# A change to a kernel

A Trainium2 kernel in raw Bass. Each change is traced through the code before it is run; then its result is given, and at the end why.

## The inputs

From the reference program:

~~~python
kernel_name = 'mk_dlrm_tower_d1_rec_r8_c2f529'
~~~

The reference program's inputs, by name, type and shape:

~~~text
dense_ctx: float32 [512, 16]
ids: int32 [512, 39]
tbl_0: float32 [12500, 32]
tbl_1: float32 [12500, 32]
tbl_2: float32 [12500, 32]
tbl_3: float32 [1000, 32]
tbl_4: float32 [1250, 32]
tbl_5: float32 [1000, 32]
tbl_6: float32 [125000, 32]
tbl_7: float32 [1000, 32]
tbl_8: float32 [12500, 32]
tbl_9: float32 [12500, 32]
tbl_10: float32 [125000, 32]
tbl_11: float32 [1000, 32]
tbl_12: float32 [125000, 32]
tbl_13: float32 [12500, 32]
tbl_14: float32 [125000, 32]
tbl_15: float32 [12500, 32]
tbl_16: float32 [12500, 32]
tbl_17: float32 [125000, 32]
tbl_18: float32 [1250, 32]
tbl_19: float32 [1250, 32]
tbl_20: float32 [12500, 32]
tbl_21: float32 [125000, 32]
tbl_22: float32 [1000, 32]
tbl_23: float32 [1000, 32]
tbl_24: float32 [1250, 32]
tbl_25: float32 [1250, 32]
tbl_26: float32 [12500, 32]
tbl_27: float32 [1250, 32]
tbl_28: float32 [1000, 32]
tbl_29: float32 [1250, 32]
tbl_30: float32 [1250, 32]
tbl_31: float32 [1000, 32]
tbl_32: float32 [12500, 32]
tbl_33: float32 [12500, 32]
tbl_34: float32 [12500, 32]
tbl_35: float32 [1000, 32]
tbl_36: float32 [1250, 32]
tbl_37: float32 [1000, 32]
tbl_38: float32 [12500, 32]
W_top1: float32 [416, 512]
b_top1: float32 [512]
W_top2: float32 [512, 256]
b_top2: float32 [256]
W_top3: float32 [256, 1]
L0_rec_W0: float32 [1521, 200]
L0_rec_W1: float32 [3900, 200]
L0_rec_W2: float32 [3900, 200]
L0_rec_b0: float32 [200]
L0_rec_b1: float32 [200]
L0_rec_b2: float32 [200]
~~~

## The kernel

This version passes the check below. Lines that stand in the diff are not repeated here, as marked.

~~~python
from contextlib import ExitStack
import concourse.bass as bass
from concourse import mybir
F32 = mybir.dt.float32
F32R = mybir.dt.float32r
I32 = mybir.dt.int32
U32 = mybir.dt.uint32
ALU = mybir.AluOpType
ACT = mybir.ActivationFunctionType
AX = mybir.AxisListType
BATCH, FIELDS, DIM = 512, 39, 32
HIDDEN, MIX = 100, 200
CONTEXT, TOP1, TOP2 = 16, 512, 256
P = 128
GROUPS, FIELD_TILES = 5, 8
LANES, HIDDEN_TILES = 25, 4
ROWS = GROUPS * LANES
CHUNK_BATCH = 8
CHUNK = CHUNK_BATCH * DIM
CHUNKS = BATCH // CHUNK_BATCH
BLOCKS = CHUNK // P
GATHERS = 3
GATHER = FIELDS * CHUNK_BATCH // GATHERS
assert GATHER * GATHERS == FIELDS * CHUNK_BATCH and GATHER <= P
UNIT = 4
UNITS_OF_LAYER = [FIELD_TILES // UNIT, FIELD_TILES * HIDDEN_TILES // UNIT, FIELD_TILES * HIDDEN_TILES // UNIT]
UNITS_PER_STEP = sum(UNITS_OF_LAYER)
PASSES_PER_STEP = 3
WHOLE = {1: 3}
# ... lines 30 to 36 stand in the diff
NUMBER = {p: n for n, p in enumerate(ORDER)}
# ... lines 38 to 55 stand in the diff
    def whole(self, n):
        return WHOLE.get(self.layer) == n
    def split(self, n, fixed=False):
        first = IS_WHOLE[:FIRST_UNIT[self.layer, self.like] + n].count(False)
        return first if self.fixed or fixed else self.chunk * SPLIT_PER_STEP + (first - self.like * SPLIT_PER_STEP)
    def slot(self, n):
        return self.split(n, fixed=True) % SLOTS
    def before_in_slot(self, n):
        unit = FIRST_UNIT[self.layer, self.like] + n
        same = [u for u in range(unit) if IS_WHOLE[u] == self.whole(n)]
        places = 1 if self.whole(n) else SLOTS
# ... lines 67 to 96 stand in the diff
            like = LOOP_FIRST + s
            run(Segment(step_passes(c + s, like), step_passes(c + s - 1, like - 1), Pass(1, c + s + 1, like + 1)))
    last = CHUNKS - 1
    run(Segment([Pass(1, last), Pass(2, last - 1), Pass(2, last)], step_passes(last - 1, last - 1)))
def pair_runs():
    runs = []
    for g in range(GROUPS):
        for lane in range(3 * FIELD_TILES):
            field = FIELD_TILES * ((g + lane // FIELD_TILES) % GROUPS) + lane % FIELD_TILES
            p = g * LANES + lane
            if field >= FIELDS:
                continue
            if runs and runs[-1][0] + runs[-1][2] == p and runs[-1][1] + runs[-1][2] == field:
                runs[-1][2] += 1
            else:
# ... lines 112 to 132 stand in the diff
        def sb(stack, name, shape, dt=F32):
            return stack.enter_context(nc.sbuf_tensor(name, shape, dt))
        def sem(name):
            return whole.enter_context(nc.semaphore(name))
        x_rows = nc.dram_tensor("x_rows", (CHUNKS, FIELDS, CHUNK), F32, kind="Internal").ap()
        w = [sb(whole, f"w{layer}_split", [P, (UNITS_OF_LAYER[layer] - (layer in WHOLE)) * UNIT, 2, MIX], F32R)
             for layer in range(3)]
        w_whole = sb(whole, "w_whole", [P, len(WHOLE), UNIT, MIX])
        mixed = sb(whole, "mixed", [P, 4, BATCH])
        sums = sb(whole, "sums", [P, 4, CHUNK_BATCH])
        hidden_bias = sb(whole, "hidden_bias", [P, 2, HIDDEN_TILES])
        direct_bias = sb(whole, "direct_bias", [P, 4])
        top1_bias = sb(whole, "top1_bias", [P, TOP1 // P])
        top2_bias = sb(whole, "top2_bias", [P, TOP2 // P])
        ident = sb(whole, "ident", [P, P])
        all_ids = sb(whole, "all_ids", [P, CHUNKS, GATHERS], I32)
        first_rows = sb(whole, "first_rows", [P, GATHERS], I32)
        rows_now = sb(whole, "rows_now", [P, GATHERS], I32)
        gathered = sb(whole, "gathered", [P, GATHERS, DIM])
        with ExitStack() as main:
            fields = [None] * SLOTS
            fields[1] = sb(main, "fields1", [P, FIELD_TILES, CHUNK])
            hidden1 = sb(main, "hidden1", [P, HIDDEN_TILES, CHUNK])
            fields[0] = sb(main, "fields0", [P, FIELD_TILES, CHUNK])
            pair = sb(main, "pair", [P, CHUNK])
            z = [sb(main, f"z{n}", [P, UNIT, CHUNK]) for n in range(SLOTS)]
            z_hi = [sb(main, f"z_hi{n}", [P, UNIT, CHUNK], F32R) for n in range(SLOTS)]
            z_lo = [sb(main, f"z_lo{n}", [P, UNIT, CHUNK], F32R) for n in range(SLOTS)]
            z_whole = sb(main, "z_whole", [P, UNIT, CHUNK])
            cross = sb(main, "cross", [P, BLOCKS, MIX])
            total = sb(main, "total", [P, BLOCKS, MIX])
# ... lines 164 to 170 stand in the diff
        top1 = sb(closing, "top1", [P, 4, TOP1])
        top1_context = sb(closing, "top1_context", [P, TOP1])
        context = sb(closing, "context", [P, BATCH])
        top2 = sb(closing, "top2", [P, TOP1 // P, TOP2])
        top3 = sb(closing, "top3", [P, TOP2 // P])
        t1 = sb(closing, "t1", [P, TOP1 // P, BATCH])
        t2 = sb(closing, "t2", [P, TOP2 // P, BATCH])
# ... lines 178 to 184 stand in the diff
        w_lo_made = sem("w_lo_made")
        small_loaded = sem("small_loaded")
        ids_loaded = sem("ids_loaded")
        padding_zero = sem("padding_zero")
        rows_made = sem("rows_made")
        rows_gathered = sem("rows_gathered")
        rows_stored = sem("rows_stored")
        fields_loaded = sem("fields_loaded")
        pair_loaded = sem("pair_loaded")
        products_made = sem("products_made")
        hi_made = sem("hi_made")
        lo_made = sem("lo_made")
        units_mixed = sem("units_mixed")
        cross_copied = sem("cross_copied")
        totals_made = sem("totals_made")
        totals_spread = sem("totals_spread")
        passes_turned = sem("passes_turned")
# ... lines 202 to 208 stand in the diff
        waits_passed = {"sp": sem("sp_waits_passed"), "pool": sem("pool_waits_passed")}
        block = whole.enter_context(nc.Block())
        def wait_alone(engine, name, semaphore, count):
            engine.wait_ge(semaphore, count)
# ... lines 213 to 222 stand in the diff
                wait_alone(sp, "sp", rows_stored, c * 16 + 16)
                for g in range(GROUPS):
                    n = min(FIELD_TILES, FIELDS - FIELD_TILES * g)
                    rows = x_rows[bass.ds(c, 1), FIELD_TILES * g:FIELD_TILES * g + n, :]
                    sp.dma_start(fields[like % SLOTS][LANES * g:LANES * (g + 1), 0:n, :],
                                 rows.to_broadcast([LANES, n, CHUNK])).then_inc(fields_loaded, 16)
                for p, f, n in PAIR_RUNS:
                    sp.dma_start(pair[p:p + n, :],
                                 x_rows[bass.ds(c, 1), f:f + n, :].rearrange("c f s -> (c f) s")
                                 ).then_inc(pair_loaded, 16)
            def store_sums(p):
# ... lines 234 to 262 stand in the diff
                        last_user = Pass(0, 1) if p.fixed and p.chunk == 1 else Pass(2, p.chunk - 2, p.like - 2)
                        wait_alone(sp, "sp", products_made, last_user.unit(last_user.units))
# ... lines 265 to 276 stand in the diff
            sp.dma_start(out, y_row[0:1, :]).then_inc(y_stored, 16)
            sp.wait_ge(y_stored, 16)
        @block.gpsimd
        def _(pool):
            pool.wait_ge(ids_loaded, 32)
            with pool.Fori(0, CHUNKS) as c:
                pool.tensor_tensor(rows_now[0:GATHER, :],
                                   all_ids[0:GATHER, bass.ds(c, 1), :].rearrange("p c q -> p (c q)"),
                                   first_rows[0:GATHER, :], ALU.add).then_inc(rows_made, 1)
                wait_alone(pool, "pool", rows_made, c + 1)
                for q in range(GATHERS):
                    pool.indirect_dma_start(
                        out=gathered[0:GATHER, q, :], out_offset=None, in_=table,
                        in_offset=bass.IndirectOffsetOnAxis(ap=rows_now[0:GATHER, q:q + 1].bitcast(U32), axis=0),
                    ).then_inc(rows_gathered, 16)
                wait_alone(pool, "pool", rows_gathered, c * (16 * GATHERS) + 16 * GATHERS)
                pool.dma_start(x_rows[bass.ds(c, 1), :, :].rearrange("c f (b d) -> (c f b) d", d=DIM)
                               .rearrange("(q p) d -> p q d", p=GATHER),
                               gathered[0:GATHER]).then_inc(rows_stored, 16)
                wait_alone(pool, "pool", rows_stored, c * 16 + 16)
        @block.scalar
        def _(act):
            act.dma_start(all_ids[0:GATHER], ids).then_inc(ids_loaded, 16)
# ... lines 300 to 312 stand in the diff
                if p.before_in_slot(n) is not None:
                    act.wait_ge(units_mixed, p.before_in_slot(n))
                act.activation(z_hi[p.slot(n)][0:ROWS], z[p.slot(n)][0:ROWS], ACT.Copy).then_inc(hi_made, 1)
            def copy_cross(p):
                act.wait_ge(units_mixed, p.unit(p.units))
                act.activation(cross[:], mix[p.bank][:, :, MIX:2 * MIX], ACT.Copy).then_inc(cross_copied, 1)
            def spread_total(p):
                act.wait_ge(totals_made, p.number() + 1)
                for b in range(BLOCKS):
                    lanes = total[:, b, 0:HIDDEN].rearrange("p (j l) -> p j l", j=HIDDEN_TILES).unsqueeze(2)
                    last = act.activation(spread[:, b].rearrange("p j (g l) -> p j g l", g=GROUPS),
                                          lanes.to_broadcast([P, HIDDEN_TILES, GROUPS, LANES]), ACT.Copy)
                last.then_inc(totals_spread, 1)
# ... lines 326 to 334 stand in the diff
                turned = turned_direct(p)
                for half, k in enumerate(range(rows.start, rows.stop)):
                    last = act.activation(turned[:, half], turned[:, half], ACT.Relu,
# ... lines 338 to 344 stand in the diff
                        copy_cross(ended[ADD])
                    if SPREAD in ended and ended[SPREAD].layer < 2:
# ... lines 347 to 387 stand in the diff
                    if n == 0:
                        dve.wait_ge(pair_loaded, p.chunk * (16 * len(PAIR_RUNS)) + 16 * len(PAIR_RUNS))
                        dve.wait_ge(fields_loaded, p.chunk * (16 * GROUPS) + 16 * GROUPS)
                    other = pair[0:ROWS, :]
# ... lines 392 to 398 stand in the diff
                elif not p.fixed or p.split(n) >= SLOTS:
                    dve.wait_ge(lo_made, p.split(n) + 1 - SLOTS)
                place = z_whole if p.whole(n) else z[p.slot(n)]
                dve.tensor_tensor(place[0:ROWS], fields[p.like % SLOTS][0:ROWS, i:i + UNIT, :],
                                  other.unsqueeze(1).to_broadcast([ROWS, UNIT, CHUNK]),
                                  ALU.mult).then_inc(products_made, 1)
            def make_lo(p, n):
                dve.wait_ge(hi_made, p.split(n) + 1)
                if p.before_in_slot(n) is not None:
                    dve.wait_ge(units_mixed, p.before_in_slot(n))
                dve.tensor_tensor(z_lo[p.slot(n)][0:ROWS], z[p.slot(n)][0:ROWS],
                                  z_hi[p.slot(n)][0:ROWS].bitcast(F32), ALU.subtract).then_inc(lo_made, 1)
            def add_cross(p):
                dve.wait_ge(cross_copied, p.number() + 1)
                if not p.fixed or p.number() > 0:
                    dve.wait_ge(passes_turned, p.number())
                dve.tensor_tensor(total[:], mix[p.bank][:, :, 0:MIX], cross[:], ALU.add).then_inc(totals_made, 1)
            def sum_columns(p):
                dve.wait_ge(passes_activated, p.number() + 1)
                if not p.fixed or p.chunk > 0:
                    dve.wait_ge(sums_stored[p.layer], p.chunk * 16)
                dve.tensor_reduce(sums[0:HIDDEN, direct_rows(p.layer), :],
                                  turned_direct(p).rearrange("p h (b d) -> p h b d", d=DIM),
                                  AX.X, ALU.add).then_inc(passes_summed, 1)
# ... lines 423 to 429 stand in the diff
                        add_cross(ended[ADD])
                    if SUM in ended:
# ... lines 432 to 454 stand in the diff
                        pe.wait_ge(whole_loaded, 16 * len(WHOLE))
                    for k in range(UNIT):
                        for b in range(BLOCKS):
                            mm = pe.matmul(mix[p.bank][:, b, 0:MIX], z_whole[0:ROWS, k, P * b:P * (b + 1)],
                                           w_whole[0:ROWS, list(WHOLE).index(p.layer), k, :], start=False,
# ... lines 460 to 473 stand in the diff
                mm.then_inc(units_mixed, 1)
            def hidden_passes(p):
                before = sum(q[0] < 2 for q in ORDER[:NUMBER[p.layer, p.like]])
                return before if p.fixed else p.chunk * 2 + (before - 2 * p.like)
            def turn(p):
                if p.layer < 2:
# ... lines 480 to 485 stand in the diff
                            at = CHUNK * (j % 2) + P * b
                            pe.transpose(mix[p.bank][0:ROWS, j // 2, at:at + P], spread[:, b, j, :], ident[:])
                    halves = range(2) if p.layer == 2 else (1,)
                    for h, half in enumerate(halves):
                        last = pe.transpose(turned_direct(p)[:, h, P * b:P * (b + 1)],
# ... lines 491 to 524 stand in the diff
    def given(name):
        return np.asarray(inputs[name])
    tables = [given(f"tbl_{f}") for f in range(FIELDS)]
    starts = np.cumsum([0] + [t.shape[0] for t in tables[:-1]]).astype(np.int32)
    by_row = np.repeat(starts, CHUNK_BATCH).reshape(GATHERS, GATHER)
    by_chunk = given("ids").reshape(CHUNKS, CHUNK_BATCH, FIELDS).transpose(0, 2, 1).reshape(CHUNKS, GATHERS, GATHER)
    arrays = {
        "table": np.concatenate(tables),
        "dense_t": np.ascontiguousarray(given("dense_ctx").T),
        "ids": np.ascontiguousarray(by_chunk.transpose(2, 0, 1)),
        "table_start": np.ascontiguousarray(by_row.T),
# ... lines 536 to 542 stand in the diff
        for turn in range(3):
            other = (g + turn) % GROUPS
# ... lines 545 to 560 stand in the diff
    arrays["bias_direct"] = np.ascontiguousarray(
        np.stack([biases[0][HIDDEN:], biases[1][HIDDEN:], biases[2][:HIDDEN], biases[2][HIDDEN:]], axis=1))
    arrays["w_top1"] = given("W_top1")
    arrays["b_top1"] = np.ascontiguousarray(given("b_top1").reshape(TOP1 // P, P).T)
    arrays["w_top2"] = given("W_top2")
    arrays["b_top2"] = np.ascontiguousarray(given("b_top2").reshape(TOP2 // P, P).T)
    arrays["w_top3"] = np.ascontiguousarray(given("W_top3").reshape(TOP2 // P, P).T)
    return arrays
def kernel(**inputs):
    import concourse.bacc as bacc
    from concourse.bass_utils import run_bass_kernel_spmd
    nc = bacc.Bacc("TRN2", target_bir_lowering=False, num_devices=1)
    arrays = lay_out(inputs)
    aps = {name: nc.dram_tensor(name, a.shape, mybir.dt.from_np(a.dtype), kind="ExternalInput").ap()
           for name, a in arrays.items()}
    out = nc.dram_tensor("out", (BATCH, 1), F32, kind="ExternalOutput").ap()
    tower(nc, out=out.rearrange("b one -> one b"), **aps)
    result = run_bass_kernel_spmd(nc, [arrays], core_ids=[0])
    return result.results[0]["out"]
~~~

## The check

Each version is built for the chip and then run in the instruction-level simulator with its race detector on. The run must end, and the outputs must be finite and agree with the reference within bounds. A version can fail by a data race, a semaphore race, a deadlock, NaN or inf, wrong values, a read of memory that it has not written, or a refusal by the build. The simulator fills memory that was never written with NaN and refuses most reads of bytes that still belong to an earlier tile.

## Change 1, to the kernel above

~~~diff
--- before.py
+++ after.py
@@ -30,7 +30,7 @@
 SPLIT_PER_STEP = UNITS_PER_STEP - len(WHOLE)
 SLOTS = 3
 ADD, SPREAD, TURN, ACTIVATE, SUM = SLOTS, SLOTS + 1, 3, SLOTS + 3, SLOTS + 4
-ORDER = [(0, 0), (1, 0), (0, 1)]
+ORDER = [(0, 0), (0, 1), (1, 0)]
 for _c in range(1, CHUNKS - 1):
     ORDER += [(1, _c), (0, _c + 1), (2, _c - 1)]
 ORDER += [(1, CHUNKS - 1), (2, CHUNKS - 2), (2, CHUNKS - 1)]
@@ -38,18 +38,25 @@
 IS_WHOLE = [WHOLE.get(layer) == n for layer, _ in ORDER for n in range(UNITS_OF_LAYER[layer])]
 FIRST_UNIT = {p: sum(UNITS_OF_LAYER[q[0]] for q in ORDER[:n]) for n, p in enumerate(ORDER)}
 LOOP_FIRST = 3
+def bank_of(layer, chunk):
+    return {(0, 1): 1, (1, 0): 2, ORDER[-1]: 0}.get((layer, chunk), layer)
 class Pass:
     def __init__(self, layer, chunk, like=None):
         self.layer, self.chunk = layer, chunk
         self.fixed = isinstance(chunk, int)
         self.like = chunk if self.fixed else like
         self.units = UNITS_OF_LAYER[layer]
-        self.bank = 0 if self.fixed and (layer, chunk) == ORDER[-1] else layer
+        self.bank = bank_of(layer, chunk) if self.fixed else layer
     def number(self, layer=None, back=0):
         layer = self.layer if layer is None else layer
         if self.fixed:
             return NUMBER[layer, self.chunk - back]
         return self.chunk * PASSES_PER_STEP + (NUMBER[layer, self.like - back] - self.like * PASSES_PER_STEP)
+    def before_in_banks(self):
+        if not self.fixed:
+            return self.number(back=1) + 1
+        before = [n + 1 for n, p in enumerate(ORDER[:self.number()]) if bank_of(*p) == self.bank]
+        return before[-1] if before else None
     def unit(self, n=0):
         first = FIRST_UNIT[self.layer, self.like] + n
         return first if self.fixed else self.chunk * UNITS_PER_STEP + (first - self.like * UNITS_PER_STEP)
@@ -67,30 +74,35 @@
         return None if len(same) < places else self.unit(n) + (same[-places] + 1 - unit)
 def step_passes(c, like):
     return [Pass(1, c, like), Pass(0, c + 1, like + 1), Pass(2, c - 1, like - 1)]
+class Idle:
+    def __init__(self, units):
+        self.units = units
 class Segment:
-    def __init__(self, passes, behind=(), ahead=None, fresh=False, weights=range(0)):
-        self.passes, self.behind, self.ahead = passes, list(behind), ahead
-        self.fresh, self.weights = fresh, weights
+    def __init__(self, passes, behind=(), ahead=None, fresh=False, pieces=None):
+        self.steps = passes
+        self.passes, self.behind, self.ahead = [p for p in passes if isinstance(p, Pass)], list(behind), ahead
+        self.fresh, self.pieces = fresh, pieces or {}
     def timeline(self):
-        units = [(p, n) for p in self.passes for n in range(p.units)]
+        units = [(p if isinstance(p, Pass) else None, n) for p in self.steps for n in range(p.units)]
         ends, at = {}, 0
         for p in reversed(self.behind):
             at -= p.units
             ends[at + p.units - 1] = p
         at = 0
-        for p in self.passes:
+        for p in self.steps:
             at += p.units
-            ends[at - 1] = p
+            if isinstance(p, Pass):
+                ends[at - 1] = p
         following = units[1:] + [(self.ahead, 0) if self.ahead else (None, 0)]
         steps = [(p, n, q, m) for (p, n), (q, m) in zip(units, following)]
         if not self.ahead:
             steps += [(None, 0, None, 0)] * SUM
         for k, (p, n, q, m) in enumerate(steps):
-            yield p, n, q, m, {k - e: done for e, done in ends.items() if k > e}
+            yield p, n, q, m, {k - e: done for e, done in ends.items() if k > e}, self.pieces.get(k, ())
 def run_segments(engine, run):
-    run(Segment([Pass(0, 0)], fresh=True, weights=PIECES_1))
-    run(Segment([Pass(1, 0), Pass(0, 1)], fresh=True, weights=PIECES_2))
-    run(Segment(step_passes(1, 1), (), Pass(1, 2), fresh=True))
+    opening = [Pass(0, 0), Idle(1), Pass(0, 1), Idle(ACTIVATE - UNITS_OF_LAYER[0] - 2), Pass(1, 0)]
+    run(Segment(opening, (), Pass(1, 1), fresh=True, pieces=PIECES_AFTER))
+    run(Segment(step_passes(1, 1), [p for p in opening if isinstance(p, Pass)], Pass(1, 2)))
     run(Segment(step_passes(2, 2), step_passes(1, 1), Pass(1, 3)))
     with engine.Fori(LOOP_FIRST, CHUNKS - 1 - (SLOTS - 1), SLOTS) as c:
         for s in range(SLOTS):
@@ -112,21 +124,13 @@
                 runs.append([p, field, 1])
     return runs
 PAIR_RUNS = pair_runs()
-PIECES = [(0, 0)] + [(layer, j) for layer in (1, 2) for j in range(HIDDEN_TILES)]
-PIECES_1 = range(1, 1 + HIDDEN_TILES)
-PIECES_2 = range(1 + HIDDEN_TILES, 1 + 2 * HIDDEN_TILES)
-def raw_place(n):
-    return (0, 1) if n == 0 else ((n - 1) % 2, 2 + (n - 1) // 2)
-def piece_tiles(n):
-    layer, j = PIECES[n]
-    whole_tile = WHOLE[layer] * UNIT if layer in WHOLE else None
-    first = FIELD_TILES * j
-    if whole_tile is None or first + FIELD_TILES <= whole_tile:
-        return slice(0, FIELD_TILES), slice(first, first + FIELD_TILES)
-    if first < whole_tile:
-        return slice(0, whole_tile - first), slice(first, whole_tile)
-    return slice(0, FIELD_TILES), slice(first - UNIT, first - UNIT + FIELD_TILES)
-assert FIELD_TILES == 2 * UNIT and 0 not in WHOLE and all(n % 2 for n in WHOLE.values())
+PIECES = [(layer, n) for layer in range(3) for n in range(UNITS_OF_LAYER[layer]) if WHOLE.get(layer) != n]
+RAWS = 3
+PIECES_BEFORE = range(0, 8)
+PIECES_AFTER = {1: range(8, 14), 8: range(14, 15), 9: range(15, 16), 10: range(16, len(PIECES))}
+def split_places(layer, n):
+    first = UNIT * (n - (n > WHOLE.get(layer, n)))
+    return slice(first, first + UNIT)
 def tower(nc, table, dense_t, ids, table_start, identity, w0, w0_mirror, w1, w2, bias_hidden, bias_direct,
           w_top1, b_top1, w_top2, b_top2, w_top3, out):
     with ExitStack() as whole:
@@ -164,7 +168,8 @@
             spread = sb(main, "spread", [P, BLOCKS, HIDDEN_TILES, ROWS])
             hidden2 = [sb(main, "hidden2_0", [P, HIDDEN_TILES, CHUNK])]
             with ExitStack() as opening:
-                raw = [sb(opening, f"raw{n}", [P, FIELD_TILES, MIX]) for n in range(2)]
+                raw = [sb(opening, f"raw{n}", [P, UNIT, MIX]) for n in range(RAWS)]
+            mirror = [z[n + 1][:, :, 0:MIX] for n in range(UNITS_OF_LAYER[0])]
             fields[2] = sb(main, "fields2", [P, FIELD_TILES, CHUNK])
             hidden2 += [sb(main, f"hidden2_{n}", [P, HIDDEN_TILES, CHUNK]) for n in (1, 2)]
         closing = whole.enter_context(ExitStack())
@@ -178,7 +183,8 @@
         y_row = sb(closing, "y_row", [P, BATCH])
         mix = [whole.enter_context(nc.psum_tensor(f"mix{n}", [P, BLOCKS, 2 * CHUNK], F32)) for n in range(3)]
         direct = [whole.enter_context(nc.psum_tensor(f"direct{n}", [P, 2 * CHUNK], F32)) for n in range(2)]
-        raw_loaded = [sem(f"raw_loaded{n}") for n in range(2)]
+        raw_loaded = [sem(f"raw_loaded{n}") for n in range(RAWS)]
+        mirror_loaded = sem("mirror_loaded")
         w0_folded = sem("w0_folded")
         whole_loaded = sem("whole_loaded")
         w_hi_made = sem("w_hi_made")
@@ -202,7 +208,7 @@
         passes_activated = sem("passes_activated")
         passes_summed = sem("passes_summed")
         sums_stored = [sem(f"sums_stored{n}") for n in range(3)]
-        top_loaded = sem("top_loaded")
+        top1_loaded, top23_loaded = sem("top1_loaded"), sem("top23_loaded")
         t1_mixed, t1_made = sem("t1_mixed"), sem("t1_made")
         t2_mixed, t2_made = sem("t2_mixed"), sem("t2_made")
         y_mixed, y_made, y_stored = sem("y_mixed"), sem("y_made"), sem("y_stored")
@@ -213,10 +219,16 @@
             engine.sem_inc(waits_passed[name], 1)
         def direct_rows(layer):
             return slice(2, 4) if layer == 2 else slice(layer, layer + 1)
+        def hidden_of(p):
+            if p.layer == 1:
+                return hidden2[p.like % SLOTS]
+            return hidden2[2] if p.fixed and p.chunk == 0 else hidden1
         def turned_direct(p):
             if p.layer == 2:
                 return mix[p.bank][0:HIDDEN, 0, :].rearrange("p (h s) -> p h s", h=2)
             return direct[p.layer][0:HIDDEN, 0:CHUNK].unsqueeze(1)
+        def t1_bank(m):
+            return mix[1 + m // 2][:, m % 2]
         @block.sync
         def _(sp):
             def load_fields(c, like):
@@ -234,29 +246,31 @@
                 wait_alone(sp, "sp", passes_summed, p.number() + 1)
                 sp.dma_start(mixed[0:HIDDEN, direct_rows(p.layer), bass.ds(p.chunk * CHUNK_BATCH, CHUNK_BATCH)],
                              sums[0:HIDDEN, direct_rows(p.layer), :]).then_inc(sums_stored[p.layer], 16)
-            sp.dma_start(raw[0][0:ROWS], w0[:, 0]).then_inc(raw_loaded[0], 16)
-            sp.dma_start(raw[1][0:ROWS], w0_mirror[:, 0]).then_inc(raw_loaded[1], 16)
+            def load_raw(n):
+                layer, unit = PIECES[n]
+                if n >= RAWS:
+                    sp.wait_ge(w_lo_made, n + 1 - RAWS)
+                sp.dma_start(raw[n % RAWS][0:ROWS], (w0, w1, w2)[layer][:, unit]).then_inc(raw_loaded[n % RAWS], 16)
+            for n in range(UNITS_OF_LAYER[0]):
+                load_raw(n)
+                sp.dma_start(mirror[n][0:ROWS], w0_mirror[:, n]).then_inc(mirror_loaded, 16)
+            load_raw(2)
             for k, layer in enumerate(WHOLE):
-                j, half = divmod(WHOLE[layer], 2)
-                source = (w1, w2)[layer - 1]
-                sp.dma_start(w_whole[0:ROWS, k], source[:, j, UNIT * half:UNIT * (half + 1)]
-                             ).then_inc(whole_loaded, 16)
+                sp.dma_start(w_whole[0:ROWS, k], (w0, w1, w2)[layer][:, WHOLE[layer]]).then_inc(whole_loaded, 16)
             for tile, source in [(hidden_bias[0:ROWS], bias_hidden), (direct_bias[0:HIDDEN], bias_direct),
                                  (top1_bias[:], b_top1), (top2_bias[:], b_top2)]:
                 sp.dma_start(tile, source).then_inc(small_loaded, 16)
             sp.dma_start(ident[:], identity).then_inc(small_loaded, 16)
+            for n in PIECES_BEFORE[3:]:
+                load_raw(n)
             sp.wait_ge(padding_zero, 3)
             load_fields(0, 0)
-            def load_raw(n):
-                layer, j = PIECES[n]
-                sp.wait_ge(w_lo_made, max(n - 1, 1))
-                tiles, _ = piece_tiles(n)
-                sp.dma_start(raw[raw_place(n)[0]][0:ROWS, tiles], (w1, w2)[layer - 1][:, j, tiles]
-                             ).then_inc(raw_loaded[raw_place(n)[0]], 16)
-            for n in PIECES_1:
+            for n in range(PIECES_BEFORE.stop, PIECES_BEFORE.stop + 6):
                 load_raw(n)
             sp.wait_ge(products_made, UNITS_OF_LAYER[0])
             load_fields(1, 1)
+            for n in range(PIECES_BEFORE.stop + 6, len(PIECES)):
+                load_raw(n)
             def run(segment):
                 for p in segment.passes:
                     if p.layer == 1 and (not p.fixed or 0 < p.chunk < CHUNKS - 1):
@@ -265,12 +279,13 @@
                         load_fields(p.chunk + 1, p.like + 1)
                 for p in segment.behind[-1:] + (segment.passes[:-1] if segment.ahead else segment.passes):
                     store_sums(p)
-                if segment.weights == PIECES_1:
-                    load_raw(PIECES_2[0])
-                    load_raw(PIECES_2[1])
-                if segment.weights == PIECES_2:
-                    load_raw(PIECES_2[2])
-                    load_raw(PIECES_2[3])
+                    if segment.ahead is None and p.layer == 1:
+                        sp.wait_ge(products_made, p.unit(p.units))
+                        sp.dma_start(top1[0:HIDDEN], w_top1[0:4 * HIDDEN, :].rearrange("(k p) n -> p k n", p=HIDDEN)
+                                     ).then_inc(top1_loaded, 16)
+                        sp.dma_start(top1_context[0:CONTEXT], w_top1[4 * HIDDEN:, :]).then_inc(top1_loaded, 16)
+                        sp.dma_start(context[0:CONTEXT], dense_t).then_inc(top1_loaded, 16)
+                if segment.pieces:
                     sp.wait_ge(padding_zero, 4)
             run_segments(sp, run)
             sp.wait_ge(y_made, 1)
@@ -300,13 +315,12 @@
             act.dma_start(first_rows[0:GATHER], table_start).then_inc(ids_loaded, 16)
             def split_weights(pieces):
                 for n in pieces:
-                    buffer, loads = raw_place(n)
-                    tiles, places = piece_tiles(n)
-                    if n == 0:
-                        act.wait_ge(w0_folded, 1)
+                    layer, unit = PIECES[n]
+                    if layer == 0:
+                        act.wait_ge(w0_folded, n + 1)
                     else:
-                        act.wait_ge(raw_loaded[buffer], 16 * loads)
-                    act.activation(w[PIECES[n][0]][0:ROWS, places, 0, :], raw[buffer][0:ROWS, tiles], ACT.Copy
+                        act.wait_ge(raw_loaded[n % RAWS], 16 * (n // RAWS) + 16)
+                    act.activation(w[layer][0:ROWS, split_places(layer, unit), 0, :], raw[n % RAWS][0:ROWS], ACT.Copy
                                    ).then_inc(w_hi_made, 1)
             def make_hi(p, n):
                 act.wait_ge(products_made, p.unit(n) + 1)
@@ -326,9 +340,8 @@
             def activate(p):
                 act.wait_ge(passes_turned, p.number() + 1)
                 if p.layer < 2:
-                    tiles = hidden1 if p.layer == 0 else hidden2[p.like % SLOTS]
                     for j in range(HIDDEN_TILES):
-                        act.activation(tiles[0:ROWS, j, :],
+                        act.activation(hidden_of(p)[0:ROWS, j, :],
                                        mix[p.bank][0:ROWS, j // 2, CHUNK * (j % 2):CHUNK * (j % 2 + 1)], ACT.Relu,
                                        bias=hidden_bias[0:ROWS, p.layer, j:j + 1])
                 rows = direct_rows(p.layer)
@@ -338,7 +351,7 @@
                                           bias=direct_bias[0:HIDDEN, k:k + 1])
                 last.then_inc(passes_activated, 1)
             def run(segment):
-                for p, n, _, _, ended in segment.timeline():
+                for p, n, _, _, ended, pieces in segment.timeline():
                     if ACTIVATE in ended:
                         activate(ended[ACTIVATE])
                     if ADD in ended:
@@ -347,41 +360,41 @@
                         spread_total(ended[SPREAD])
                     if p and not p.whole(n):
                         make_hi(p, n)
-                split_weights(segment.weights)
-            split_weights(range(1))
+                    split_weights(pieces)
+            split_weights(PIECES_BEFORE)
             act.wait_ge(small_loaded, 16 * 5)
             run_segments(act, run)
             act.wait_ge(products_made, CHUNKS * UNITS_PER_STEP)
-            act.dma_start(top1[0:HIDDEN], w_top1[0:4 * HIDDEN, :].rearrange("(k p) n -> p k n", p=HIDDEN)
-                          ).then_inc(top_loaded, 16)
-            act.dma_start(top1_context[0:CONTEXT], w_top1[4 * HIDDEN:, :]).then_inc(top_loaded, 16)
-            act.dma_start(context[0:CONTEXT], dense_t).then_inc(top_loaded, 16)
-            act.dma_start(top2[:], w_top2.rearrange("(k p) n -> p k n", p=P)).then_inc(top_loaded, 16)
-            act.dma_start(top3[:], w_top3).then_inc(top_loaded, 16)
+            act.dma_start(top2[:], w_top2.rearrange("(k p) n -> p k n", p=P)).then_inc(top23_loaded, 16)
+            act.dma_start(top3[:], w_top3).then_inc(top23_loaded, 16)
             for m in range(TOP1 // P):
                 act.wait_ge(t1_mixed, m + 1)
-                act.activation(t1[:, m], mix[m // 2][:, m % 2], ACT.Relu, bias=top1_bias[:, m:m + 1]).then_inc(t1_made, 1)
+                act.activation(t1[:, m], t1_bank(m), ACT.Relu, bias=top1_bias[:, m:m + 1]).then_inc(t1_made, 1)
             for m in range(TOP2 // P):
                 act.wait_ge(t2_mixed, m + 1)
-                act.activation(t2[:, m], mix[2][:, m], ACT.Relu, bias=top2_bias[:, m:m + 1]).then_inc(t2_made, 1)
+                act.activation(t2[:, m], direct[m][:], ACT.Relu, bias=top2_bias[:, m:m + 1]).then_inc(t2_made, 1)
             act.wait_ge(y_mixed, 1)
-            act.activation(y_row[0:1, :], direct[0][0:1, :], ACT.Copy).then_inc(y_made, 1)
+            act.activation(y_row[0:1, :], mix[0][0:1, 0, :], ACT.Copy).then_inc(y_made, 1)
         @block.vector
         def _(dve):
             first_row = (FIELDS // FIELD_TILES) * LANES // 32 * 32
             dve.memset(pair[:], 0.0).then_inc(padding_zero, 1)
             for n in range(2):
                 dve.memset(fields[n][first_row:P, FIELD_TILES - 1, :], 0.0).then_inc(padding_zero, 1)
-            dve.wait_ge(raw_loaded[0], 16)
-            dve.wait_ge(raw_loaded[1], 16)
-            dve.tensor_tensor(raw[0][0:ROWS], raw[0][0:ROWS], raw[1][0:ROWS], ALU.add).then_inc(w0_folded, 1)
+            for n in range(UNITS_OF_LAYER[0]):
+                dve.wait_ge(raw_loaded[n], 16)
+                dve.wait_ge(mirror_loaded, 16 * UNITS_OF_LAYER[0])
+                dve.tensor_tensor(raw[n][0:ROWS], raw[n][0:ROWS], mirror[n][0:ROWS], ALU.add).then_inc(w0_folded, 1)
             def split_weights(pieces):
                 for n in pieces:
-                    split = w[PIECES[n][0]]
-                    tiles, places = piece_tiles(n)
+                    layer, unit = PIECES[n]
+                    split = w[layer][0:ROWS, split_places(layer, unit)]
                     dve.wait_ge(w_hi_made, n + 1)
-                    dve.tensor_tensor(split[0:ROWS, places, 1, :], raw[raw_place(n)[0]][0:ROWS, tiles],
-                                      split[0:ROWS, places, 0, :].bitcast(F32), ALU.subtract).then_inc(w_lo_made, 1)
+                    dve.tensor_tensor(split[:, :, 1, :], raw[n % RAWS][0:ROWS], split[:, :, 0, :].bitcast(F32),
+                                      ALU.subtract).then_inc(w_lo_made, 1)
+                    if n == len(PIECES) - 1:
+                        dve.wait_ge(w_lo_made, len(PIECES))
+                        dve.memset(fields[2][first_row:P, FIELD_TILES - 1, :], 0.0).then_inc(padding_zero, 1)
             def make_products(p, n):
                 j, i = divmod(n * UNIT, FIELD_TILES)
                 if p.layer == 0:
@@ -392,7 +405,7 @@
                 else:
                     if n == 0:
                         dve.wait_ge(passes_activated, p.number(p.layer - 1) + 1)
-                    other = (hidden1 if p.layer == 1 else hidden2[p.like % SLOTS])[0:ROWS, j, :]
+                    other = hidden_of(Pass(p.layer - 1, p.chunk, p.like))[0:ROWS, j, :]
                 if p.whole(n):
                     if p.before_in_slot(n) is not None:
                         dve.wait_ge(units_mixed, p.before_in_slot(n))
@@ -423,7 +436,7 @@
             def run(segment):
                 if segment.fresh:
                     make_products(segment.passes[0], 0)
-                for p, n, q, m, ended in segment.timeline():
+                for p, n, q, m, ended, pieces in segment.timeline():
                     if q:
                         make_products(q, m)
                     if ADD in ended:
@@ -432,23 +445,16 @@
                         sum_columns(ended[SUM])
                     if p and not p.whole(n):
                         make_lo(p, n)
-                split_weights(segment.weights)
-                if segment.weights == PIECES_2:
-                    dve.wait_ge(w_lo_made, len(PIECES))
-                    dve.memset(fields[2][first_row:P, FIELD_TILES - 1, :], 0.0).then_inc(padding_zero, 1)
-            split_weights(range(1))
+                    split_weights(pieces)
+            split_weights(PIECES_BEFORE)
             run_segments(dve, run)
         @block.tensor
         def _(pe):
             def mix_unit(p, n):
-                if n == 0:
-                    if p.fixed:
-                        pe.wait_ge(w_lo_made, 1 if p.layer == 0 else len(PIECES) if p.layer == 2 else 2)
-                    if not p.fixed or p.chunk > 0:
-                        banks_last = p.number(back=1) if p.bank == p.layer else p.number(layer=p.bank)
-                        pe.wait_ge(passes_summed, banks_last + 1)
-                if p.fixed and (p.layer, p.chunk) == (1, 0) and n % 2 == 0:
-                    pe.wait_ge(w_lo_made, 2 + n // 2)
+                if n == 0 and p.before_in_banks() is not None:
+                    pe.wait_ge(passes_summed, p.before_in_banks())
+                if p.fixed and p.chunk == 0 and not p.whole(n):
+                    pe.wait_ge(w_lo_made, PIECES.index((p.layer, n)) + 1)
                 if p.whole(n):
                     pe.wait_ge(products_made, p.unit(n) + 1)
                     if p.fixed:
@@ -460,14 +466,14 @@
                                            stop=(n == p.units - 1 and k == UNIT - 1), skip_group_check=True)
                     mm.then_inc(units_mixed, 1)
                     return
-                first = n * UNIT - (UNIT if n > WHOLE.get(p.layer, n) else 0)
+                weights = w[p.layer][0:ROWS, split_places(p.layer, n)]
                 for made, part, columns in ((hi_made, z_hi, 2), (lo_made, z_lo, 1)):
                     pe.wait_ge(made, p.split(n) + 1)
                     for k in range(UNIT):
                         for b in range(BLOCKS):
                             mm = pe.matmul(mix[p.bank][:, b, 0:columns * MIX],
                                            part[p.slot(n)][0:ROWS, k, P * b:P * (b + 1)],
-                                           w[p.layer][0:ROWS, first + k, 0:columns, :].rearrange("p c n -> p (c n)"),
+                                           weights[:, k, 0:columns, :].rearrange("p c n -> p (c n)"),
                                            start=(n == 0 and k == 0 and part is z_hi),
                                            stop=(n == p.units - 1 and k == UNIT - 1 and part is z_lo),
                                            skip_group_check=True)
@@ -480,6 +486,8 @@
                     pe.wait_ge(totals_spread, hidden_passes(p) + 1)
                 else:
                     pe.wait_ge(totals_made, p.number() + 1)
+                if p.fixed and p.layer < 2 and p.chunk > 0:
+                    pe.wait_ge(passes_summed, p.number(back=1) + 1)
                 for b in range(BLOCKS):
                     if p.layer < 2:
                         for j in range(HIDDEN_TILES):
@@ -491,34 +499,38 @@
                                             total[:, b, HIDDEN * half:HIDDEN * (half + 1)], ident[:])
                 last.then_inc(passes_turned, 1)
             def run(segment):
-                for p, n, _, _, ended in segment.timeline():
+                for p, n, _, _, ended, pieces in segment.timeline():
                     if TURN in ended:
                         turn(ended[TURN])
                     if p:
                         mix_unit(p, n)
             pe.wait_ge(small_loaded, 16 * 5)
             run_segments(pe, run)
-            pe.wait_ge(top_loaded, 16 * 5)
-            for n in range(3):
-                pe.wait_ge(sums_stored[n], 16 * CHUNKS)
+            pe.wait_ge(top1_loaded, 16 * 3)
+            pe.wait_ge(sums_stored[0], 16 * CHUNKS)
+            pe.wait_ge(sums_stored[1], 16 * CHUNKS)
             for m in range(TOP1 // P):
                 columns = slice(P * m, P * (m + 1))
-                pe.matmul(mix[m // 2][:, m % 2], top1_context[0:CONTEXT, columns], context[0:CONTEXT, :],
-                          start=True, stop=False)
-                for k in range(4):
-                    mm = pe.matmul(mix[m // 2][:, m % 2], top1[0:HIDDEN, k, columns], mixed[0:HIDDEN, k, :],
+                pe.matmul(t1_bank(m), top1_context[0:CONTEXT, columns], context[0:CONTEXT, :], start=True, stop=False)
+                for k in range(2):
+                    pe.matmul(t1_bank(m), top1[0:HIDDEN, k, columns], mixed[0:HIDDEN, k, :], start=False, stop=False)
+            pe.wait_ge(sums_stored[2], 16 * CHUNKS)
+            for m in range(TOP1 // P):
+                for k in range(2, 4):
+                    mm = pe.matmul(t1_bank(m), top1[0:HIDDEN, k, P * m:P * (m + 1)], mixed[0:HIDDEN, k, :],
                                    start=False, stop=(k == 3))
                 mm.then_inc(t1_mixed, 1)
+            pe.wait_ge(top23_loaded, 16 * 2)
             for m in range(TOP2 // P):
                 for k in range(TOP1 // P):
                     if m == 0:
                         pe.wait_ge(t1_made, k + 1)
-                    mm = pe.matmul(mix[2][:, m], top2[:, k, P * m:P * (m + 1)], t1[:, k], start=(k == 0),
+                    mm = pe.matmul(direct[m][:], top2[:, k, P * m:P * (m + 1)], t1[:, k], start=(k == 0),
                                    stop=(k == TOP1 // P - 1))
                 mm.then_inc(t2_mixed, 1)
             for k in range(TOP2 // P):
                 pe.wait_ge(t2_made, k + 1)
-                mm = pe.matmul(direct[0][0:1, :], top3[:, k:k + 1], t2[:, k], start=(k == 0), stop=(k == TOP2 // P - 1))
+                mm = pe.matmul(mix[0][0:1, 0, :], top3[:, k:k + 1], t2[:, k], start=(k == 0), stop=(k == TOP2 // P - 1))
             mm.then_inc(y_mixed, 1)
 def lay_out(inputs):
     import numpy as np
@@ -536,7 +548,7 @@
         "identity": np.eye(P, dtype=np.float32),
     }
     raw = given("L0_rec_W0").reshape(FIELDS, FIELDS, MIX)
-    w0 = np.zeros((ROWS, 1, FIELD_TILES, MIX), raw.dtype)
+    w0 = np.zeros((ROWS, FIELD_TILES, MIX), raw.dtype)
     w0_mirror = np.zeros_like(w0)
     for g in range(GROUPS):
         m = slice(FIELD_TILES * g, min(FIELD_TILES * (g + 1), FIELDS))
@@ -545,16 +557,16 @@
             n = slice(FIELD_TILES * other, min(FIELD_TILES * (other + 1), FIELDS))
             p = g * LANES + turn * FIELD_TILES
             rows = slice(p, p + n.stop - n.start)
-            w0[rows, 0, 0:m.stop - m.start] = raw[m, n].transpose(1, 0, 2)
+            w0[rows, 0:m.stop - m.start] = raw[m, n].transpose(1, 0, 2)
             if turn:
-                w0_mirror[rows, 0, 0:m.stop - m.start] = raw[n, m]
-    arrays["w0"], arrays["w0_mirror"] = w0, w0_mirror
+                w0_mirror[rows, 0:m.stop - m.start] = raw[n, m]
+    arrays["w0"], arrays["w0_mirror"] = (a.reshape(ROWS, -1, UNIT, MIX) for a in (w0, w0_mirror))
     for layer in (1, 2):
         raw = given(f"L0_rec_W{layer}").reshape(FIELDS, HIDDEN, MIX)
         padded = np.zeros((GROUPS * FIELD_TILES, HIDDEN, MIX), raw.dtype)
         padded[:FIELDS] = raw
         tiled = padded.reshape(GROUPS, FIELD_TILES, HIDDEN_TILES, LANES, MIX).transpose(0, 3, 2, 1, 4)
-        arrays[f"w{layer}"] = np.ascontiguousarray(tiled.reshape(ROWS, HIDDEN_TILES, FIELD_TILES, MIX))
+        arrays[f"w{layer}"] = np.ascontiguousarray(tiled.reshape(ROWS, -1, UNIT, MIX))
     biases = [given(f"L0_rec_b{n}") for n in range(3)]
     by_lane = np.stack([b[:HIDDEN].reshape(HIDDEN_TILES, LANES).T for b in biases[:2]], axis=1)
     arrays["bias_hidden"] = np.ascontiguousarray(np.tile(by_lane, (GROUPS, 1, 1)))
~~~

### Trace

1. The diff in order.
- `ORDER`: `(0, 1)` moves ahead of `(1, 0)`; `NUMBER`, `FIRST_UNIT` and `IS_WHOLE` follow.
- `bank_of`, `before_in_banks`: the PSUM bank of each pass and the wait before its reuse.
- `Idle`, `Segment.steps`, `pieces`: one opening segment with idle steps.
- `PIECES`, `RAWS = 3`, `split_places`: weights are split by unit.
- `raw` becomes three [128, 4, 200] buffers; `mirror` lies in `z[1]` and `z[2]`.
- Semaphores: `raw_loaded` x3, `mirror_loaded`, `top1_loaded`, `top23_loaded`.
- `hidden_of`: the first hidden result goes to `hidden2[2]`.
- SP: load order, early `top1` loads. ACT and DVE: split loops. PE: waits, and a closing on `mix[1]`, `mix[2]`, `direct`, `mix[0]`.
- `lay_out`: `w0`, `w1`, `w2` become (125, units, 4, 200).

2. Numbering. Units are 2, 8 and 8 per layer. The new order gives (0,0)=0, (0,1)=1, (1,0)=2, (1,1)=3, (0,2)=4, (2,0)=5. First units are 0, 2, 4, 12. From (1,1) up to (1,63), everything has the regular 3 and 18 stride. The passes that the loop mixes use `like` of at least 2, and `back=1` reaches (1,2), (0,3) or (2,1), all regular. `hidden_passes` gives 2 for (1,0) and 3 for (1,1), matching 2c+1. The formulas hold.

3. Opening timeline. `Idle(ACTIVATE - 2 - 2)` is 2 steps, so (0,0) is k=0..1, (0,1) is 3..4, (1,0) is 7..14. For (0,0): ADD and TURN at 4, SPREAD 5, ACTIVATE 7, SUM 8. For (0,1): 7, 8, 10, 11. For (1,0) the ends fall in the next segment, where `behind` puts its end at -1. There (0,1) and (0,0) are already 9 and 11 steps old at k=0, beyond SUM=7, so nothing runs twice. `ahead` Pass(1,1) makes the first product at k=14, which replaces the removed `fresh=True`.

4. Can the opening deadlock? PE k=4 `turn` of (0,0) waits for `totals_spread` 1 from ACT k=5. ACT k=4 needs `units_mixed` 2 and products 4, neither from PE k=4. DVE k=4 adds after ACT's copy. DVE k=6 makes the product of (1,0) after `passes_activated` 1, from ACT k=7; that needs only PE's turn at k=4.
PE k=7 turns (0,1): it waits for `totals_spread` 2 (ACT k=8) and, by the new line, `passes_summed` 1 (DVE k=8). DVE k=8 first makes product (1,0) unit 2, split 6, which needs `lo_made` 4: unit 1 of (0,1). ACT k=8 and DVE k=8 need for slot 2 `units_mixed` 3, done at PE k=3. ACT k=9 needs 4, from PE k=4. ACT k=11, slot 1, needs 5, from PE k=7 after the turn. No cycle.

5. The new turn wait protects `direct[0]`, which (0,0) and (0,1) share although their mix banks differ. Without shared banks the old bank wait would not cover it; `pe.wait_ge(passes_summed, p.number(back=1) + 1)` does. In loop passes bank equals layer, so `before_in_banks` covers both.

6. Banks. (0,0) uses 0, (0,1) 1, (1,0) 2. Then (1,1) waits for `passes_summed` 2, (0,2) for 1, (2,0) for 3. SUM of (0,1) is at DVE k=11, before PE's (1,1); SUM of (1,0) is at k=6 of segment two, before (2,0) at k=10. The last pass waits for (0,63) in bank 0. Each reader of a bank has finished.

7. Weight loads. Pieces number 2+7+8=17. Piece n lands in `raw[n % 3]` after `w_lo_made` n-2, and ACT waits for 16*(n//3)+16, so one DMA per semaphore is in flight. Pieces 0 and 1 go through `w0_folded`; the fold waits for its own raw and for `mirror_loaded` 32, both mirror DMAs, so no partial count is taken for a full one. The Trainium skill's DMA page warns of intermediate counts; 32 is the full total here.
Pieces 8..13 are split at k=1. SP issues them after `load_fields(0, 0)`, which precedes `products_made` 2. Piece 13 needs `w_lo_made` 11, provided by piece 10 in the same loop. Pieces 14..16 follow `load_fields(1, 1)` and need 12..14. SP has not entered `run` yet, so no store wait blocks them.

8. Does `mirror` in `z[1]`, `z[2]` collide with products? Unit 1 writes `z[1]` on DVE. Before that DVE has waited for `w_hi_made` 2, and ACT reached it only after `w0_folded` 2. Both folds are complete.

9. Are weights ready? PE waits for `PIECES.index(...) + 1` for each split unit of chunk 0; (0,1) follows (0,0) on PE, and the whole unit waits for `whole_loaded`. `split_places(1, 4)` is tiles 12..15 of 28. The reshape to (125, 8, 4, 200) gives unit 2j+half, as `WHOLE` index 3 expects.

10. Raw overlap. The three raws take 9600 bytes; stack placement puts `fields[2]` on 0..8191, `hidden2_1` on 8192..12287, `hidden2_2` from 12288. `hidden_of` writes `hidden2[2]` for chunk 0 at k=7, while pieces 14..16 still use raw: disjoint. `fields[2]` is cleared after `w_lo_made` 17 at k=10, and SP waits for `padding_zero` 4 before segment two's load. `hidden2[1]` is first written in segment two. Reading matches writing: (1,0) reads `hidden_of(Pass(0, 0))`, (1,1) reads `hidden1`.

11. Shared scratch. `cross` of (0,1) is written at ACT k=7 after ACT saw `totals_made` 1 at k=5. `total` waits for `passes_turned` 1; `spread` is rewritten after `totals_made` 2, hence after that turn. `sums` of (0,1) waits for `sums_stored[0]` 16, from SP's store of (0,0), which segment one issues. (1,0) is stored through `behind[-1:]`.

12. Early `top1`. It is 8192 bytes over `fields[1]`; `top1_context` and `context` are 4096 over `hidden1`. SP waits for all products of (1,63). Chunks 62 and 63 use field slots 2 and 0, and (2,61) in slot 1 came earlier. `hidden1` was last read by (1,63). `top2`, `top3` still wait for every product. No live bytes are taken.

13. Closing PSUM. The early half of t1 writes `mix[1]` and `mix[2]` before `sums_stored[2]`. Is (2,62) still reading `mix[2]`? Its SUM is 7 steps after its end, on DVE before the `make_lo` of (2,63) unit 7 and its ADD. PE waited for that `lo_made` and for `totals_made` in the last turn; the Trainium skill's PSUM page calls VectorE's queue strict FIFO, and these increments fire on completion. ACT's activate precedes that SUM through `passes_activated`. Closed. `mix[1]` is covered by `sums_stored[1]`. `direct[0]`, `direct[1]` follow `sums_stored[0]` and `[1]`, and y in `mix[0]` follows `sums_stored[2]`.
The four t1 groups stay open together, but each has its own bank, so no `start` clears another's bits. Rows 0 and 1 of `mixed` are complete before k=0,1; rows 2 and 3 wait for `sums_stored[2]`. `t1` writes over old `fields0`, `pair` and `z` come after `t1_mixed`, hence after all sums.

14. Weighing. No fault was found. The riskiest access is t1 into `mix[2]`, closed by the last turn's `totals_made` wait behind DVE's SUM of (2,62); next is `direct[0]`, closed by the new turn wait. The loading and the ending add a little doubt. The forecast is a pass.

Verdict before the run: it passes the check (chance of passing: 86 in 100).

### Result

The version passed the check.

## Why change 1 passed

A near version deadlocked:

~~~text
DeadlockException: Deadlock detected!
simulate(): machine quiescent with 41 timeline(s) still parked — deadlock:
  core 0 I-1348: parked on SemWait { wait: SyncWait { sync_type: semaphore, id: 115, ant_name: Some("pair_loaded"), wait_mode: sem_ge_imm, wait_value: Some(224), wait_reg: None }, receive_overhead_ns: 11 }
  core 0 I-2515: parked on SemWait { wait: SyncWait { sync_type: semaphore, id: 118, ant_name: Some("lo_made"), wait_mode: sem_ge_imm, wait_value: Some(2), wait_reg: None }, receive_overhead_ns: 29 }
~~~

From that version to this one (the hunks that bear on the fault; 5 others are left out):

~~~diff
--- before.py
+++ after.py
@@ -94,7 +101,7 @@
             yield p, n, q, m, {k - e: done for e, done in ends.items() if k > e}, self.pieces.get(k, ())
 def run_segments(engine, run):
-    opening = [Pass(0, 0), Pass(0, 1), Idle(ACTIVATE - UNITS_OF_LAYER[0] - 1), Pass(1, 0)]
+    opening = [Pass(0, 0), Idle(1), Pass(0, 1), Idle(ACTIVATE - UNITS_OF_LAYER[0] - 2), Pass(1, 0)]
     run(Segment(opening, (), Pass(1, 1), fresh=True, pieces=PIECES_AFTER))
-    run(Segment(step_passes(1, 1), opening[:2] + opening[3:], Pass(1, 2)))
+    run(Segment(step_passes(1, 1), [p for p in opening if isinstance(p, Pass)], Pass(1, 2)))
     run(Segment(step_passes(2, 2), step_passes(1, 1), Pass(1, 3)))
     with engine.Fori(LOOP_FIRST, CHUNKS - 1 - (SLOTS - 1), SLOTS) as c:
@@ -121,6 +128,5 @@
 RAWS = 3
 PIECES_BEFORE = range(0, 8)
-PIECES_AFTER = {1: range(8, 11), 4: range(11, 12), 5: range(12, 13), 6: range(13, 14), 8: range(14, 15),
-                9: range(15, 16), 10: range(16, len(PIECES))}
+PIECES_AFTER = {1: range(8, 14), 8: range(14, 15), 9: range(15, 16), 10: range(16, len(PIECES))}
 def split_places(layer, n):
     first = UNIT * (n - (n > WHOLE.get(layer, n)))
~~~

The opening could most easily break in a cycle between SP and DVE, and `Idle(1)` after `Pass(0, 0)` prevents it.

SP issues pieces 8 to 13 before `load_fields(1, 1)`. `load_raw(11)` waits for `w_lo_made` 9, while `PIECES_BEFORE` gives only 8.

In the near version `Pass(0, 1)` follows at once. At k=1 DVE therefore runs `make_products(q, m)` for (0, 1) before `make_lo` and `split_weights`. That product waits for `pair_loaded` 112 + 112 = 224 (seven runs of 16 per chunk), which SP sends only in `load_fields(1, 1)`. SP stays at `load_raw(11)`, and neither moves.

The message prints the 224 wait, likely DVE's, and `lo_made` 2, likely PE waiting for unit 1 of (0, 0), whose `make_lo` stands behind the blocked product. SP's wait is not among the printed lines.

With `Idle(1)`, q is None at k=1. DVE makes that lo and splits `1: range(8, 14)`, so `w_lo_made` can reach 14; `load_raw(13)` needs 11. SP then passes `products_made` 2 and loads chunk 1 for the product at k=2. The idle step alone breaks this cycle: the old `range(8, 11)` would also reach 11 (not run).

The deciding rule, in-order waits on each engine, comes from the code and the message.

On a chip. No chip run of this version is shown, and a pass in the simulator leaves that open.

The trace in hindsight. The forecast was right. One detail in step 2 is wrong as worded: `hidden_passes` matches 2c+1 for (1, 1), but for (1, 0) it gives 2 where 2c+1 is 1; that pass takes the fixed branch, so nothing depends on it. Step 7 came nearest to the fault: "Piece 13 needs `w_lo_made` 11, provided by piece 10 in the same loop". It did not ask what DVE must finish before that loop. Step 4 searched for a cycle among PE, ACT and DVE and left out SP, so the wait for `pair_loaded` 224 and the purpose of the first idle step were missed. The pass settles the doubt about the loading and the ending for this check only.

To carry over. When passes are moved earlier while one DMA queue carries both weights and fields, follow each queued load's wait to the engine that frees its buffer, and check that this engine does not first wait for a load further down that queue.
